# A change to a kernel

A Trainium2 kernel in raw Bass. Each change is traced through the code before it is run; then its result is given, and at the end why.

## The inputs

The reference program's inputs, by name, type and shape:

~~~text
x: float32 [4, 2048, 512]
ctx_1024: float32 [4, 77, 512]
L0_xattn_Wq: float32 [512, 512]
L0_xattn_Wo: float32 [512, 512]
L0_ffn_clip_x: float32 [1]
L0_ffn_clip_down: float32 [1]
L0_ffn_w_gate: float32 [1408, 512]
L0_ffn_w_up: float32 [1408, 512]
L0_ffn_w_down: float32 [512, 1408]
~~~

## The kernel

This version passes the check below. Parts that the changes do not touch are left out, as marked.

~~~python
from contextlib import ExitStack
import numpy as np
import concourse.bass as bass
from concourse import mybir
P = 128
F32 = mybir.dt.float32
F32R = mybir.dt.float32r
BF16 = mybir.dt.bfloat16
I8 = mybir.dt.int8
ACT = mybir.ActivationFunctionType
ALU = mybir.AluOpType
AX = mybir.AxisListType
RMAX = bass.bass_isa.ReduceOp.max
BATCH, SEQ, D = 4, 2048, 512
KEYS = 77
HEADS = 16
DH = D // HEADS
INNER = 1408
EPS = 1e-5
QMAX = 127.0
KT = D // P
HG = P // DH
GROUPS = D // P
TOK = 512
TT = TOK // P
BLOCKS = BATCH * SEQ // TOK
BPB = SEQ // TOK
TILES = BLOCKS * TT
IT = INNER // P
SM_SCALE = float(DH) ** -0.5
HELD_FROM = 11
STEPS = 4 * BLOCKS
assert GROUPS == 4 and TT == 4 and BPB % 2 == 0 and BLOCKS % 2 == 0 and HELD_FROM % 2 == 1
def held(b, p):
    if b is None or b < HELD_FROM:
        return p
    return 2 + b - HELD_FROM if b < BLOCKS - 1 else HELD_FROM % 2
HELD = [(HELD_FROM - 1, (HELD_FROM - 1) % 2), (BLOCKS - 1, held(BLOCKS - 1, 1))] + [
    (b, held(b, b % 2)) for b in range(HELD_FROM, BLOCKS - 1)]
NH = len(HELD)
ORDER = [b for b, _ in HELD] + list(range(BLOCKS - NH))
BUFFER = [HELD[k % NH][1] for k in range(BLOCKS)]
def after(eng, sem, n, cap=STEPS):
    if isinstance(n, int):
        if n <= 0:
            return
        n = min(n, cap)
    eng.wait_ge(sem, n)
class Chain:
    def __init__(self, eng, sem):
        self.eng, self.sem, self.n, self.base = eng, sem, 0, 0
    def step(self, ins):
        ins.then_inc(self.sem, 1)
        self.n += 1
        self.eng.wait_ge(self.sem, self.base + self.n)
    def enter_loop(self, u, per_turn):
        self.before, self.per = self.base + self.n, per_turn
        self.base, self.n = u * per_turn + self.before, 0
    def leave_loop(self, turns):
        assert self.n == self.per, self.n
        self.base, self.n = self.before + turns * self.per, 0
def xattn_ffn(nc, x, xT_all, ctxT, WqT, WoT, clip_x, clip_down, w_gate, w_up, w_down, ident, headmask, negsel, out):
    dram = lambda n, s, dt: nc.dram_tensor(n, s, dt, kind="Internal").ap()
# ... lines 64 to 72 left out
    with ExitStack() as top:
        keep = lambda n, s, dt=F32: top.enter_context(nc.sbuf_tensor(n, s, dt))
        sem = lambda n: top.enter_context(nc.semaphore(n))
        id32 = keep("id32", [P, P])
        id16 = keep("id16", [P, P], BF16)
        wscale = keep("wscale", [P, 2 * IT])
        dscale = keep("dscale", [P, D])
        sig = keep("sig", [P, 2])
        mom = keep("mom", [P, BLOCKS, TT, 4])
        xlnv, xr0, xrt, xrs, xlo, xhi = (keep("x_" + n, [P, TILES]) for n in ("lnv", "r0", "rt", "rs", "lo", "hi"))
        clip = keep("x_clip", [P, 1])
        spread = (xlnv, xr0, xrt, xrs, xlo, xhi, clip)
# ... lines 85 to 89 left out
        with ExitStack() as ffn:
            keep2 = lambda n, s, dt=F32: ffn.enter_context(nc.sbuf_tensor(n, s, dt))
# ... lines 92 to 98 left out
        with ExitStack() as ffn:
            keep2 = lambda n, s, dt=F32: ffn.enter_context(nc.sbuf_tensor(n, s, dt))
            keep2("n_gu", [P, 2 * IT, KT, P], BF16)
            hc8 = keep2("c_c8", [P, 2, IT, TOK], I8)
        with ExitStack() as early:
            keep1 = lambda n, s, dt=F32: early.enter_context(nc.sbuf_tensor(n, s, dt))
# ... lines 105 to 108 left out
            attend(nc, x_t, x_k, ctxT, WqT, WoT, clip_x, clip_down, w_gate, w_up, w_down, ident, headmask, negsel,
                   x1_d, gu_d, dn_d, dsc_d, rs_d, id32, id16, wscale, dscale, sig, mom, spread, xT, wq, xs, xt32,
                   gu, x1, dn, x1_out, x1_in, gu_in, dn_in, ds_in)
        with ExitStack() as ffn:
            keep2 = lambda n, s, dt=F32: ffn.enter_context(nc.sbuf_tensor(n, s, dt))
# ... lines 114 to 116 left out
            expand(nc, x1_d, h_d, gu, c8, sg, x1, h, hmax, mom, spread, sig, wscale, id32, id16, x1_out, x1_in, gu_in)
            contract(nc, h_d, x1_d, out_t, gu, dn, hc8, y, h, x1, hmax, sig, dscale, id32, dn_in, ds_in)
class Item:
    def __init__(self, n):
        self.n, self.block, self.g = n, n // GROUPS, n % GROUPS
        self.par, self.batch, self.ring = self.block % 2, self.block // BPB, n % RINGQ
RINGQ = 7
RINGS, RINGX = 4, 4
SQ = 32
STAT_LAGS = ((9, 0, TT), (8, TT, 2 * TT), (9, 2 * TT, 3 * TT), (11, 3 * TT, STEPS))
class Step:
    def __init__(self, i):
        self.i, self.raw = i, i % 2
        self.down = i >= 2 * IT
        self.row, c = divmod(i - 2 * IT, 2 * DCH) if self.down else (i, 0)
        self.measured = not self.down or c < DCH
        self.coded = not self.down or c >= DCH
        self.c = c % DCH if self.down else 0
        self.width = min(D, INNER - D * self.c) if self.down else D
        self.last = not self.down or c == DCH - 1
        self.code = i if not self.down else 2 * IT + DCH * self.row + self.c
        self.scale = i if not self.down else 2 * IT + self.row
        self.ring = self.code % 2
DCH = -(-INNER // D)
WSTEPS = 2 * IT + 2 * DCH * KT
WCODES = 2 * IT + DCH * KT
WROWS = 2 * IT + KT
GU_CHUNKS = ((0, 4), (4, 8), (8, IT))
W_FIRST = 4
WARM_LOADS, WARM_LEFT, WARM_MAX, WARM_CODES, WARM_TILE, WARM_TURNED, WARM_END, WARM_DOWN = 8, 8, 4, 8, 1, 3, 7, 7
def attend(nc, x_t, x_k, ctxT, WqT, WoT, clip_x, clip_down, w_gate, w_up, w_down, ident, headmask, negsel,
           x1_d, gu_d, dn_d, dsc_d, rs_d, id32, id16, wscale, dscale, sig, mom, spread, xT, wq, xs, xt32,
           gu, x1, dn, x1_out, x1_in, gu_in, dn_in, ds_in):
    PER = GROUPS * BPB
    NK = BATCH * KEYS
    xlnv, xr0, xrt, xrs, xlo, xhi, clip = spread
    m4 = mom[:].rearrange("p b t m -> p (b t) m")
    FRONT = slice(0, TILES - TT)
    mean, var, top, low = (m4[:, FRONT, k] for k in range(4))
    with ExitStack() as st:
        sb = lambda n, s, dt=F32: st.enter_context(nc.sbuf_tensor(n, s, dt))
        ps = lambda n, s, dt=F32: st.enter_context(nc.psum_tensor(n, s, dt))
        sem = lambda n: st.enter_context(nc.semaphore(n))
        wo = sb("a_wo", [P, 2, KT, D], F32R)
        xr = sb("a_xr", [P, TT, D])
        with ExitStack() as pro:
            wc32 = pro.enter_context(nc.sbuf_tensor("p_wc32", [P, KT, D], F32))
        qT = sb("a_qT", [P, RINGQ, 2, TOK], F32R)
        with ExitStack() as pro:
            tmp = lambda n, s, dt=F32: pro.enter_context(nc.sbuf_tensor(n, s, dt))
# ... lines 167 to 190 left out
        with ExitStack() as pro:
            wo32 = pro.enter_context(nc.sbuf_tensor("p_wo32", [P, KT, D], F32))
# ... lines 193 to 211 left out
        S = ps("a_S", [P, 4, 512])
        Q = ps("a_Q", [P, 512])
        O = ps("a_O", [P, 512])
        A = ps("a_A", [P, 512])
        DN = ps("a_DN", [P, 512])
# ... lines 217 to 227 left out
        xl_own, xr0_rdy, k32_rdy = sem("a_xl_own"), sem("a_xr0_rdy"), sem("a_k32_rdy")
        w_measured, w_scaled, w_coded, w_cast = (sem("w_" + n) for n in ("measured", "scaled", "coded", "cast"))
        (w_in, c_in, cx_lo, wo_hi, wo_lo, consts, mx_zero, statted, r0_rdy, rs_rdy, rs_out, r_turned, rsb_rdy,
         xT_h, xT_l, q_done, q_scaled, qT_h, qT_l, scored, m_scored, maxed, m_turned, mT_rdy, exped,
# ... lines 232 to 238 left out
        FIRST = -9
        SLOTS = range(FIRST, STEPS + 9)
        def at(k, lag):
            return Item(k + lag) if 0 <= k + lag < STEPS else None
        def measured_at(k):
            return [Item(k + lag) for lag, lo, hi in STAT_LAGS if lo <= k + lag < hi]
        turn_of = {n.n: i for i, n in enumerate(n for k in SLOTS for n in measured_at(k))}
        def xs_turn(n):
            return turn_of[n.n] - TT
        def block_measured(b):
            return 1 + max(turn_of[TT * b + g] for g in range(TT))
        def row_stored_at(k):
            n = at(k, 6) if k == 2 else at(k, 7)
            return n if n and n.g == 0 and n.block > 1 and (n.block == 2) == (k == 2) else None
        def q_bank(n):
            return (Q, O, DN)[n] if n < 3 else O if n == 4 else Q
        Q_FREE = (0, 0, 0, 1, 2, 4)
        def maxima_at(k):
            return {-3: (), -2: (0,), -1: (1, 2)}.get(k, (k + 3,))
        def projection(n):
            return O[:] if n.block < BLOCKS - 1 else S[:, n.g]
        def weight(i):
            return Step(i) if 0 <= i < WSTEPS else None
        def v_bank(b):
            return (A, DN)[b % 2]
        with nc.Block() as block:
            @block.sync
            def _(sp):
# ... lines 267 to 294 left out
                def turn_weight(w):
                    sp.wait_ge(w_cast, w.code + 1)
                    after(sp, w_out[w.ring], 16 * (w.code // 2), 1 << 30)
                    sp.dma_start_transpose(wT[:, w.ring, 0:w.width // P], wb[:, w.ring, 0:w.width]).then_inc(w_turned[w.ring], 16)
                def store_weight(w):
                    sp.wait_ge(w_turned[w.ring], 16 * (w.code // 2 + 1))
                    dst = dn_d[w.row, :, D * w.c:D * w.c + w.width] if w.down else gu_d[w.i]
                    sp.dma_start(dst, wT[:, w.ring, 0:w.width // P].rearrange("p k n -> p (k n)")).then_inc(w_out[w.ring], 16)
                for k in SLOTS:
                    if (n := at(k, -5)) and n.block > 0:
# ... lines 305 to 329 left out
                    if k == W_FIRST + WSTEPS + 8:
                        sp.wait_ge(ds_out, 16 * (P // SQ))
                        sp.dma_start(dscale[:], dsc_d.rearrange("(o r) p -> o (r p)", o=1).to_broadcast([P, D])).then_inc(ds_in, 16)
                        for r in range(2):
                            sp.wait_ge(w_out[r], 16 * (WCODES // 2))
# ... lines 335 to 355 left out
                    if c == 5:
                        sp.wait_ge(xT_l, STEPS)
                        sp.wait_ge(statted, STEPS)
                        sp.dma_start(dn[:].rearrange("p r k n -> p r (k n)"), dn_d.rearrange("r p n -> p r n")).then_inc(dn_in, 16)
            @block.gpsimd
            def _(pool):
                nc.gpsimd.memset(allones[:], 1.0).then_inc(consts, 1)
                nc.gpsimd.memset(epsb[:], EPS).then_inc(consts, 1)
                pool.wait_ge(cx_in, 16)
                pool.wait_ge(p_hi, 2)
                nc.gpsimd.tensor_tensor(cx[:, 1].rearrange("p k n -> p (k n)"), cx32[:].rearrange("p k n -> p (k n)"),
                                        cx[:, 0].rearrange("p k n -> p (k n)").bitcast(F32), ALU.subtract).then_inc(cx_lo, 1)
                def spread_k(b, j):
                    nc.gpsimd.tensor_scalar(kbd[:, b % 2, :, j], kt[:, b, 0].bitcast(F32), hmask[:, j:j + 1], None,
                                            ALU.mult).then_inc(kbd_rdy, 1)
                for k in SLOTS:
                    if (n := at(k, -3)):
                        pool.wait_ge(aT_h, n.n + 1)
                        nc.gpsimd.tensor_tensor(aT[:, n.par, 1, n.g], att[:], aT[:, n.par, 0, n.g].bitcast(F32),
                                                ALU.subtract).then_inc(aT_l, 1)
                    if (n := at(k, 8)):
                        pool.wait_ge(xT_h, n.n + 1)
                        nc.gpsimd.tensor_tensor(xT[:, n.par, 1, n.g], xt32[:, n.n % RINGX], xT[:, n.par, 0, n.g].bitcast(F32),
                                                ALU.subtract).then_inc(xT_l, 1)
                    if (n := at(k, 4)):
                        pool.wait_ge(qT_h, n.n + 1)
                        nc.gpsimd.tensor_tensor(qT[:, n.ring, 1], q32[:], qT[:, n.ring, 0].bitcast(F32), ALU.subtract).then_inc(qT_l, 1)
                    if k == -5:
                        nc.gpsimd.memset(mx[:], 0.0).then_inc(mx_zero, 1)
                        nc.gpsimd.memset(ones[:], 1.0).then_inc(consts, 1)
                        pool.wait_ge(c_in, 16)
                        nc.gpsimd.tensor_copy(negw[:], neg[:].unsqueeze(2).to_broadcast([P, GROUPS, KEYS])).then_inc(consts, 1)
                        pool.wait_ge(mask_in, 16)
                        pool.wait_ge(k_hi, GROUPS)
                        for j in range(HG):
                            spread_k(0, j)
                    if 0 <= k < KT:
                        pool.wait_ge(wo_hi, k + 1)
                        nc.gpsimd.tensor_tensor(wo[:, 1, k], wo32[:, k], wo[:, 0, k].bitcast(F32), ALU.subtract).then_inc(wo_lo, 1)
                    b, j = k // PER + 1, k % PER - 4
                    if 0 <= j < HG and 1 <= b < BATCH:
                        after(pool, m_scored, PER * (b - 1))
                        spread_k(b, j)
                    if k == 8:
                        nc.gpsimd.tensor_copy(id16[:], id32[:])
                    if (w := weight(k - W_FIRST - 2)) and w.coded:
                        pool.wait_ge(w_coded, w.code + 1)
                        after(pool, w_turned[w.ring], 16 * (w.code // 2), 1 << 30)
                        nc.gpsimd.tensor_copy(wb[:, w.ring, 0:w.width], wc[:, w.ring, 0:w.width]).then_inc(w_cast, 1)
            @block.scalar
            def _(act):
                nc.scalar.preload_act_table_set("natural_log_exp_and_others")
                def split_wq(n):
                    act.wait_ge(wq_in[n], 16)
                    nc.scalar.activation(wr[:, 0, 2 * n:2 * n + 2], wq32[:, 2 * n:2 * n + 2], ACT.Copy).then_inc(p_hi, 1)
                def root(b):
                    act.wait_ge(statted, block_measured(b))
                    nc.scalar.activation(lnv[:], mv[:, b % 2, :, 1], ACT.Ln, bias=epsb[:, 0:1]).then_inc(own_a, 1)
                    act.wait_ge(own_a, b + 1)
                    nc.scalar.activation(r0[:], lnv[:], ACT.Exp, scale=-0.5).then_inc(r0_rdy, 1)
                def copy_v(b):
                    act.wait_ge(v_done, b + 1)
                    nc.scalar.activation(v[:, b], v_bank(b)[0:KEYS], ACT.Copy).then_inc(v_rdy, 1)
# ... lines 419 to 422 left out
                for k in SLOTS:
# ... lines 424 to 457 left out
                    if (n := at(k, 4)):
                        after(act, scored, n.n - RINGQ + 1)
                        act.wait_ge(q_scaled, n.n + 1)
                        nc.scalar.activation(qT[:, n.ring, 0], q32[:], ACT.Copy).then_inc(qT_h, 1)
                    if k == -1:
                        for b in range(BATCH):
# ... lines 464 to 472 left out
                    if (w := weight(k - W_FIRST - 1)) and w.coded:
                        act.wait_ge(w_raw_in[w.raw], 16 * (w.i // 2 + 1))
                        act.wait_ge(w_scaled, w.scale + 1)
                        after(act, w_cast, w.code - 1)
                        nc.scalar.activation(wc[:, w.ring, 0:w.width], wraw[:, w.raw, 0:w.width], ACT.Copy,
                                             scale=winv[:, w.scale:w.scale + 1]).then_inc(w_coded, 1)
            @block.vector
            def _(dve):
# ... lines 481 to 485 left out
                def measure(w):
                    dve.wait_ge(w_raw_in[w.raw], 16 * (w.i // 2 + 1))
                    col = slice(w.scale, w.scale + 1)
                    top = dmax[:, w.c:w.c + 1] if w.down else wmax[:, col]
                    nc.vector.tensor_reduce(top, wraw[:, w.raw, 0:w.width], AX.X, ALU.max, apply_absolute_value=True).then_inc(w_measured, 1)
                    if w.last:
                        dve.wait_ge(w_measured, 2 * IT + DCH * w.row + w.c + 1 if w.down else w.i + 1)
                        if w.down:
                            own.step(nc.vector.tensor_reduce(wmax[:, col], dmax[:], AX.X, ALU.max))
                        sc = dsc[:, w.row:w.row + 1] if w.down else wscale[:, col]
                        own.step(nc.vector.tensor_scalar(sc, wmax[:, col], 1.0 / QMAX, None, ALU.mult))
                        nc.vector.reciprocal(winv[:, col], sc).then_inc(w_scaled, 1)
                for k in SLOTS:
                    if k == FIRST:
# ... lines 500 to 502 left out
                        for j in range(KT):
                            nc.vector.scalar_tensor_tensor(out=wc32[:, j], in0=A[:], scalar=-1.0 / D, in1=wq32[:, j],
                                                           op0=ALU.mult, op1=ALU.add).then_inc(centred, 1)
                        for n in range(2):
                            dve.wait_ge(wc_hi, n + 1)
# ... lines 508 to 519 left out
                    if k == -2:
                        dve.wait_ge(esig_rdy, 1)
                        own.step(nc.vector.tensor_scalar(esig[:], esig[:], 1.0, None, ALU.add))
                        own.step(nc.vector.reciprocal(sig[:], esig[:]))
                    done = at(k, -3)
                    if done:
                        dve.wait_ge(rcp_rdy, done.n + 1)
                        dve.wait_ge(valued, done.n + 1)
                        after(dve, aT_l, done.n)
                        nc.vector.tensor_tensor(att[:], A[:], rcp[:], ALU.mult).then_inc(att_rdy, 1)
                    for n in measured_at(k):
                        i = turn_of[n.n]
# ... lines 532 to 541 left out
                    if (n := at(k, -8)):
                        t = xr[:, n.g]
                        dve.wait_ge(x1_rdy, n.n + 1)
                        own.step(nc.vector.bn_stats(bst1[:], t))
                        nc.vector.tensor_reduce(mom[:, n.block, n.g, 3:4], t, AX.X, ALU.min)
                        nc.vector.bn_aggr(mom[:, n.block, n.g, 0:2], bst1[:]).then_inc(mom_rdy, 1)
                    if k == STEPS + 3:
# ... lines 549 to 554 left out
                        own.step(nc.vector.scalar_tensor_tensor(out=xrt[:, FRONT], in0=var, scalar=EPS, in1=xr0[:, FRONT],
                                                                op0=ALU.add, op1=ALU.mult))
                        own.step(nc.vector.scalar_tensor_tensor(out=xrt[:, FRONT], in0=xrt[:, FRONT], scalar=-0.5, in1=xr0[:, FRONT],
                                                                op0=ALU.mult, op1=ALU.mult))
                        own.step(nc.vector.scalar_tensor_tensor(out=xrs[:, FRONT], in0=xrt[:, FRONT], scalar=1.5, in1=xr0[:, FRONT],
                                                                op0=ALU.add, op1=ALU.mult))
                        own.step(nc.vector.tensor_tensor(xhi[:, FRONT], xhi[:, FRONT], xrs[:, FRONT], ALU.mult))
                        own.step(nc.vector.tensor_scalar(xrs[:, FRONT], xrs[:, FRONT], clip[:, 0:1], QMAX, ALU.mult, ALU.mult))
                    if k % 4 == 1 and (n := at(k, -1)):
                        dve.wait_ge(m_turned, n.block + 1)
                        nc.vector.tensor_copy(mT[:], A[:]).then_inc(mT_rdy, 1)
                    if (n := at(k, 4)):
# ... lines 567 to 572 left out
                        if n.block > 1:
                            dve.wait_ge(rsb_in[n.par], 16 * (n.block // 2))
                        nc.vector.tensor_tensor(q32[:], q_bank(n.n)[:], rsb[:, n.par], ALU.mult).then_inc(q_scaled, 1)
                    for n in (Item(m) for m in maxima_at(k) if 0 <= m < STEPS):
                        dve.wait_ge(m_scored, n.n + 1)
# ... lines 578 to 582 left out
                    for n in measured_at(k):
# ... lines 584 to 589 left out
                        dve.wait_ge(r0_rdy, n.block + 1)
                        own.step(nc.vector.tensor_tensor(rt[:], r0[:], r0[:], ALU.mult))
                        own.step(nc.vector.scalar_tensor_tensor(out=rt[:], in0=mv[:, n.par, :, 1], scalar=EPS, in1=rt[:],
                                                                op0=ALU.add, op1=ALU.mult))
                        own.step(nc.vector.tensor_scalar(rt[:], rt[:], -0.5, 1.5, ALU.mult, ALU.add))
                        if n.block < 2:
                            nc.vector.tensor_tensor(rs[:, 0:TT], rt[:], r0[:], ALU.mult).then_inc(rs_rdy, 1)
                        else:
                            own.step(nc.vector.tensor_tensor(rs[:, 0:TT], rt[:], r0[:], ALU.mult))
                            nc.vector.transpose(rsT[:], rs[:]).then_inc(rs_rdy, 1)
                    if (w := weight(k - W_FIRST - 1)) and w.measured:
# ... lines 601 to 604 left out
                    if (n := at(k, -7)):
# ... lines 606 to 608 left out
                        nc.vector.memset(hold[:], 0.0)
                        nc.vector.tensor_tensor_reduce(t, projection(n), t, 1.0, -3.0e38, ALU.add, ALU.max,
                                                       mom[:, n.block, n.g, 2:3]).then_inc(x1_rdy, 1)
            @block.tensor
            def _(pe):
# ... lines 614 to 635 left out
                def project_v(b):
                    if b % 2 == 0:
                        pe.wait_ge(rsb_rdy, 1)
                    else:
                        pe.wait_ge(q_scaled, 3)
                    pe.wait_ge(k32_rdy, 1)
                    after(pe, v_rdy, b - 1)
                    for g in range(GROUPS):
                        mm = nc.tensor.transpose(v_bank(b)[0:KEYS, P * g:P * (g + 1)], k32[:, g, KEYS * b:KEYS * (b + 1)], id32[:])
                    mm.then_inc(v_done, 1)
                def turn_rs(b):
                    pe.wait_ge(centred, KT)
                    pe.wait_ge(id_in, 16)
                    pe.wait_ge(rs_rdy, b + 1)
                    after(pe, rsb_rdy, b)
                    if b == 1:
                        pe.wait_ge(v_rdy, BATCH)
                    for t in range(TT):
                        mm = nc.tensor.transpose(A[:, P * t:P * (t + 1)], rs[:, t:t + 1].to_broadcast([P, P]), id32[:])
                    mm.then_inc(r_turned, 1)
                def maximum(n):
                    if n:
                        after(pe, exped, n.n - 4)
                        after(pe, maxed, n.n)
                        if n.n % PER == 0:
                            pe.wait_ge(kbd_rdy, HG * (n.batch + 1))
                            pe.wait_ge(k_lo, GROUPS)
                        pe.wait_ge(qT_h, n.n + 1)
                        for t in range(TT):
                            mm = nc.tensor.matmul(S[:, t, 0:HG * KEYS], qT[:, n.ring, 0, P * t:P * (t + 1)],
                                                  kbd[:, n.batch % 2, n.g].rearrange("p h k -> p (h k)"), start=True, stop=True)
                        mm.then_inc(m_scored, 1)
# ... lines 668 to 680 left out
                for k in SLOTS:
                    now = at(k, -2)
                    if now:
# ... lines 684 to 690 left out
                        for kp, qp in ((0, 0), (0, 1), (1, 0)):
                            for h in range(HG):
                                rows = slice(DH * h, DH * (h + 1))
                                nc.tensor.matmul(S[0:KEYS, h], kt[rows, now.batch, kp, now.g], qT[rows, now.ring, qp],
                                                 start=(kp + qp == 0), stop=False)
                        for h in range(HG):
# ... lines 697 to 755 left out
def expand(nc, x1_d, h_d, gu, c8, sg, x1, h, hmax, mom, spread, sig, wscale, id32, id16, x1_out, x1_in, gu_in):
    GU = 3
    with ExitStack() as st:
        sb = lambda n, s, dt=F32: st.enter_context(nc.sbuf_tensor(n, s, dt))
        ps = lambda n, s, dt=F32: st.enter_context(nc.psum_tensor(n, s, dt))
        sem = lambda n: st.enter_context(nc.semaphore(n))
        lnv, r0, rt, rs, lo, hi, clip = spread
        REST = slice(TILES - TT, TILES)
        xmul = sb("x_mul", [P, TILES])
        xadd = sb("x_add", [P, TILES])
        gus = sb("x_gus", [P, 2 * IT])
        tmax, gmax, sx, inv, epsb = (sb("x_" + n, [P, 1]) for n in ("tmax", "gmax", "sx", "inv", "epsb"))
# ... lines 768 to 770 left out
        G = ps("e_G", [P, GU, TOK])
        U = ps("e_U", [P, GU, TOK])
        T = ps("e_T", [P, 2, 2 * TOK], BF16)
# ... lines 774 to 779 left out
        CHUNKS = GU_CHUNKS
        m4 = mom[:].rearrange("p b t m -> p (b t) m")
        mean, var, top, low = (m4[:, :, k] for k in range(4))
        def bank_before(t):
            return GU if t >= GU else (IT - max(s for s in range(IT) if s % GU == t % GU)) + t
        def run(engine, blk):
            for b in range(BLOCKS):
                blk(b // 2, b % 2)
        def number(u, p):
            return 2 * u + p if isinstance(u, int) else None
        def more(u, p):
            return number(u, p) != BLOCKS - 1
        def place(u, p):
            return held(number(u, p), p)
        with nc.Block() as block:
            @block.sync
            def _(sp):
                def turn(u, p):
                    b = 2 * u + p
                    sp.wait_ge(cast, b)
                    after(sp, upped, (b - 1) * IT, 1 << 30)
                    for t in range(TT):
                        sp.dma_start_transpose(cT[:, p, :, P * t:P * (t + 1)], cb[:, p, t]).then_inc(cT_rdy[p], 16)
                def blk(u, p):
                    b = 2 * u + p
                    if number(u, p) is None or number(u, p) < BLOCKS - 2:
                        sp.wait_ge(coded, (b + 1) * TT)
                        for g in range(TT):
                            sp.wait_ge(x1_out[g], 16 * (b + 3))
                        sp.dma_start(x1[:, p], x1_d[b + 2]).then_inc(x1_in[p], 16)
                    for a, z in CHUNKS:
                        if number(u, p) < HELD_FROM - 1:
                            sp.wait_ge(h_rdy, b * IT + z)
                            sp.dma_start(h_d[b, :, TOK * a:TOK * z], h[:, p, a:z].rearrange("p t n -> p (t n)")).then_inc(h_out[p], 16)
                        if a == 0 and more(u, p):
                            turn(u + p, 1 - p)
                run(sp, blk)
                for p in range(2):
                    sp.wait_ge(coded, (BLOCKS - 1 + p) * TT)
                    sp.dma_start(x1[:, p], x1_d[ORDER[p]]).then_inc(x1_in[p], 16)
                for p in range(2):
                    sp.wait_ge(x1_in[p], 16 * (BLOCKS // 2 + 1))
                for p in range(2):
                    sp.wait_ge(h_out[p], 16 * len(CHUNKS) * ((HELD_FROM - 1) // 2))
            @block.scalar
            def _(act):
                def code(u, p, t):
                    b = 2 * u + p
                    if t == 0:
                        act.wait_ge(x1_in[p], 16 * (u + 1))
                        if b == 1:
                            act.wait_ge(s_scale, 2)
                        if b == 2:
                            act.wait_ge(first_turned, TT)
                        after(act, cT_rdy[p], 16 * TT * (u - 1 + p), 1 << 30)
                    nc.scalar.activation(c8[:, p, t], x1[:, p, t], ACT.Identity, bias=xadd[:, bass.ds(b * TT + t, 1)],
                                         scale=xmul[:, bass.ds(b * TT + t, 1)]).then_inc(coded, 1)
                    if t == TT - 1 and b > 0:
                        act.wait_ge(coded, (b + 1) * TT)
                        nc.scalar.activation(cb[:, p], c8[:, p], ACT.Copy).then_inc(cast, 1)
                def blk(u, p):
                    b = 2 * u + p
                    for t in range(IT):
                        act.wait_ge(gated, b * IT + t + 1)
                        s = (p * IT + t) % 2
                        after(act, h_rdy, b * IT + t - 1, 1 << 30)
                        if b + t == 0:
                            act.wait_ge(s_acc, 1)
                        nc.scalar.activation(sg[:, s], G[:, t % GU], ACT.Silu, scale=gus[:, t:t + 1]).then_inc(silued, 1)
                        if more(u, p) and 1 <= t <= TT:
                            code(u + p, 1 - p, t - 1)
                act.wait_ge(s_eps, 1)
                nc.scalar.activation(lnv[:, REST], var[:, REST], ACT.Ln, bias=epsb[:, 0:1]).then_inc(s_aown, 1)
                act.wait_ge(s_aown, 1)
                nc.scalar.activation(r0[:, REST], lnv[:, REST], ACT.Exp, scale=-0.5).then_inc(s_r0, 1)
                nc.scalar.preload_act_table_set("silu_and_others")
                act.wait_ge(s_scale, 1)
                for t in range(TT):
                    code(0, 0, t)
                act.wait_ge(first_turned, TT)
                for k in (1, 3):
                    nc.scalar.activation(cT[:, 0, k], T[:, k % 2, TOK * (k // 2):TOK * (k // 2 + 1)], ACT.Copy).then_inc(first_odd, 1)
                run(act, blk)
            @block.vector
            def _(dve):
# ... lines 865 to 870 left out
                own.step(nc.vector.scalar_tensor_tensor(out=rt[:, REST], in0=var[:, REST], scalar=EPS, in1=r0[:, REST],
                                                        op0=ALU.add, op1=ALU.mult))
                own.step(nc.vector.scalar_tensor_tensor(out=rt[:, REST], in0=rt[:, REST], scalar=-0.5, in1=r0[:, REST],
                                                        op0=ALU.mult, op1=ALU.mult))
                own.step(nc.vector.scalar_tensor_tensor(out=rs[:, REST], in0=rt[:, REST], scalar=1.5, in1=r0[:, REST],
                                                        op0=ALU.add, op1=ALU.mult))
                own.step(nc.vector.tensor_tensor(hi[:, REST], hi[:, REST], rs[:, REST], ALU.mult))
                nc.vector.tensor_reduce(tmax[:], hi[:], AX.X, ALU.max).then_inc(s_tmax, 1)
                own.step(nc.vector.tensor_scalar(rs[:, REST], rs[:, REST], clip[:, 0:1], QMAX, ALU.mult, ALU.mult))
                dve.wait_ge(s_gmax, 1)
                own.step(nc.vector.tensor_reduce(gmax[:], U[:, GU - 1, 0:P], AX.X, ALU.max))
                own.step(nc.vector.reciprocal(inv[:], gmax[:]))
                for a, z in ((0, TT), (TT, TILES)):
                    own.step(nc.vector.tensor_scalar(xmul[:, a:z], rs[:, a:z], inv[:, 0:1], None, ALU.mult))
                    nc.vector.scalar_tensor_tensor(out=xadd[:, a:z], in0=mean[:, a:z], scalar=-1.0, in1=xmul[:, a:z],
                                                   op0=ALU.mult, op1=ALU.mult).then_inc(s_scale, 1)
                own.step(nc.vector.tensor_scalar(sx[:], gmax[:], sig[:, 0:1], 1.0 / QMAX, ALU.mult, ALU.mult))
                own.step(nc.vector.tensor_scalar(gus[:], wscale[:], sx[:, 0:1], None, ALU.mult))
                nc.vector.memset(hm[:, 2], 0.0).then_inc(s_acc, 1)
                def late(b, t):
                    return b == BLOCKS - 1 and t == IT - 1
                def measure_h(b, p, t):
                    dve.wait_ge(h_rdy, b * IT + t + 1)
                    nc.vector.tensor_reduce(hm[:, p, t:t + 1], h[:, place(b // 2, p), t], AX.X, ALU.max, apply_absolute_value=True)
                def blk(u, p):
                    b = 2 * u + p
                    for t in range(IT):
# ... lines 898 to 908 left out
                        nc.vector.scalar_tensor_tensor(out=h[:, place(u, p), t], in0=U[:, t % GU], scalar=gus[:, IT + t:IT + t + 1],
                                                       in1=sg[:, s], op0=ALU.mult, op1=ALU.mult).then_inc(h_rdy, 1)
                        if t > 0 and not late(b, t):
                            measure_h(b, p, t - 1)
                    if b == BLOCKS - 1:
                        dve.wait_ge(h_rdy, b * IT + IT)
                        nc.vector.tensor_reduce(hm[:, p, IT - 1:IT], h[:, place(u, p), IT - 1], AX.X, ALU.max, apply_absolute_value=True)
                        return
                    dve.wait_ge(h_rdy, b * IT + IT)
                    nc.vector.tensor_reduce(hm[:, p, IT - 1:IT], h[:, place(u, p), IT - 1], AX.X, ALU.max,
# ... lines 919 to 923 left out
                    dve.wait_ge(coded, t + 1)
                    nc.vector.tensor_copy(cb[:, 0, t], c8[:, 0, t]).then_inc(first_cast, 1)
                dve.wait_ge(first_turned, TT)
                for k in (0, 2):
                    nc.vector.tensor_copy(cT[:, 0, k], T[:, k % 2, TOK * (k // 2):TOK * (k // 2 + 1)]).then_inc(first_even, 1)
                for g in range(TT):
                    dve.wait_ge(x1_out[g], 16 * BLOCKS)
                run(dve, blk)
            @block.tensor
            def _(pe):
                def blk(u, p):
                    b = 2 * u + p
                    after(pe, cT_rdy[p], 16 * TT * (u + p), 1 << 30)
                    for t in range(IT):
                        if number(u, p) == 0:
                            for n, (a, z) in enumerate(CHUNKS):
                                if t == a:
                                    pe.wait_ge(gu_in[n], 32)
                        n = b * IT + t - bank_before(t) + 1
                        after(pe, silued, n, 1 << 30)
                        for k in range(KT):
                            if b + t == 0:
                                pe.wait_ge(first_odd if k % 2 else first_even, k // 2 + 1)
                            mm = nc.tensor.matmul(G[:, t % GU], gu[:, t, k], cT[:, p, k], start=(k == 0), stop=(k == KT - 1))
                        mm.then_inc(gated, 1)
                        after(pe, h_rdy, n, 1 << 30)
                        for k in range(KT):
                            mm = nc.tensor.matmul(U[:, t % GU], gu[:, IT + t, k], cT[:, p, k],
                                                  start=(k == 0), stop=(k == KT - 1))
                        mm.then_inc(upped, 1)
                def warm(n):
                    for _ in range(n):
                        nc.tensor.matmul(G[:, GU - 1], gu[:, 0, 0], gu[:, 0].rearrange("p k n -> p (k n)"), start=True, stop=True)
                pe.wait_ge(gu_in[0], 32)
                warm(WARM_MAX)
                pe.wait_ge(s_tmax, 1)
                nc.tensor.transpose(U[:, GU - 1, 0:P], tmax[:].to_broadcast([P, P]), id32[:]).then_inc(s_gmax, 1)
                warm(WARM_CODES)
                for t in range(TT):
                    pe.wait_ge(first_cast, t + 1)
                    for k in range(KT):
                        mm = nc.tensor.transpose(T[:, k % 2, TOK * (k // 2) + P * t:TOK * (k // 2) + P * (t + 1)],
                                                 cb[:, 0, t, P * k:P * (k + 1)], id16[:])
                    mm.then_inc(first_turned, 1)
                    warm(WARM_TILE if t < TT - 1 else WARM_TURNED)
                run(pe, blk)
                pe.wait_ge(h_rdy, BLOCKS * IT - 2)
                warm(WARM_END)
def contract(nc, h_d, x1_d, out_t, gu, dn, c8, y, h, x1, hmax, sig, dscale, id32, dn_in, ds_in):
    with ExitStack() as st:
        sb = lambda n, s, dt=F32: st.enter_context(nc.sbuf_tensor(n, s, dt))
        ps = lambda n, s, dt=F32: st.enter_context(nc.psum_tensor(n, s, dt))
        sem = lambda n: st.enter_context(nc.semaphore(n))
        tmax, gmax, sh = (sb("h_" + n, [P, 1]) for n in ("tmax", "gmax", "sh"))
        hinv = sb("h_inv", [P, 1])
        dns = sb("h_dns", [P, D])
        cb = gu[:].rearrange("p t k n -> p (t k n)").rearrange("p (b t n) -> p b t n", b=2, t=IT)
        z = sb("c_z", [P, 2, TT, D])
        Y = ps("c_Y", [P, 2 * TT, D])
        s_tmax, s_gmax, s_hinv, s_own = (sem("h_" + n) for n in ("tmax", "gmax", "hinv", "own"))
        h_in = [[sem(f"c_h_in{n}{b}") for b in range(NH)] for n in range(2)]
        x1_in = [sem(f"c_x1_in{r}") for r in range(4)]
        y_out = [sem(f"c_y_out{r}") for r in range(4)]
        last_out = sem("c_last_out")
        coded, cast, downed, scaled, added, last_added = (sem("c_" + n) for n in (
            "coded", "cast", "downed", "scaled", "added", "last_added"))
        CH = ((0, 6), (6, IT))
        FIRST_CH = ((0, 1), (1, 2), (2, 4), (4, 6), (6, 8), (8, IT))
        LAST = BLOCKS - 1
        def pieces(k):
            return FIRST_CH if k == 0 else CH
        def upto(k, tile):
            return sum(len(pieces(b)) for b in range(k)) + sum(hi <= tile for _, hi in pieces(k))
        HALF = D // 2
        def half(e):
            return Y[:, TT * (LAST % 2) + TT - 1, 0:HALF] if e == 0 else Y[:, TT - TT * (LAST % 2), 0:HALF]
        def ring(k):
            return x1[:, k % 4] if k % 4 < 2 else z[:, k % 4 - 2]
        with nc.Block() as block:
            @block.sync
            def _(sp):
                def load_x1(k):
                    sp.dma_start(ring(k), x1_d[ORDER[k]]).then_inc(x1_in[k % 4], 16)
                load_x1(2)
                load_x1(3)
                for k in range(BLOCKS + 1):
                    if k >= 2:
                        sp.wait_ge(added, (k - 1) * TT)
                        sp.dma_start(out_t[ORDER[k - 2]], ring(k - 2)).then_inc(y_out[(k - 2) % 4], 16)
                    if 3 <= k < LAST:
                        sp.wait_ge(y_out[(k - 3) % 4], 16 * ((k - 3) // 4 + 1))
                        load_x1(k + 1)
                for t in range(TT - 1):
                    sp.wait_ge(last_added, t + 1)
                    sp.dma_start(out_t[ORDER[LAST], :, t], ring(LAST)[:, t]).then_inc(last_out, 16)
                for e in range(2):
                    cols = slice(HALF * e, HALF * (e + 1))
                    sp.wait_ge(last_added, TT + e)
                    sp.dma_start(out_t[ORDER[LAST], :, TT - 1, cols], ring(LAST)[:, TT - 1, cols]).then_inc(last_out, 16)
                for r in range(4):
                    sp.wait_ge(y_out[r], 16 * len(range(r, LAST, 4)))
                sp.wait_ge(last_out, 16 * (TT + 1))
            def residual_in(eng, k):
                if k >= 2:
                    eng.wait_ge(x1_in[k % 4], 16 * (k // 4 + (k % 4 >= 2)))
            @block.gpsimd
            def _(pool):
                for k in range(LAST):
                    residual_in(pool, k)
                    for t in range(TT):
                        i = k * TT + t
                        pool.wait_ge(scaled, i + 1)
                        nc.gpsimd.tensor_tensor(ring(k)[:, t], ring(k)[:, t], y[:, i % 2], ALU.add).then_inc(added, 1)
            @block.scalar
            def _(act):
                def load_h(k, n):
                    a, e = CH[n]
                    act.wait_ge(coded, upto(k, e))
                    nc.scalar.dma_start(h[:, BUFFER[k], a:e].rearrange("p t n -> p (t n)"),
                                        h_d[ORDER[k + NH], :, TOK * a:TOK * e]).then_inc(h_in[n][k % NH], 16)
                act.wait_ge(s_hinv, 1)
                for k in range(BLOCKS):
                    if k >= 2:
                        act.wait_ge(cast, upto(k - 2, IT))
                    n = 0
                    for lo, hi in pieces(k):
                        if k >= NH:
                            act.wait_ge(h_in[CH.index((lo, hi))][k % NH], 16 * (k // NH))
                        nc.scalar.activation(c8[:, k % 2, lo:hi], h[:, BUFFER[k], lo:hi], ACT.Copy, scale=hinv[:, 0:1]).then_inc(coded, 1)
                        if k < BLOCKS - NH and lo >= CH[n][1]:
                            load_h(k, n)
                            n += 1
                    if k < BLOCKS - NH:
                        load_h(k, n)
            @block.vector
            def _(dve):
                own = Chain(dve, s_own)
                def to_bf16(k):
                    after(dve, downed, (k - 1) * TT, 1 << 30)
                    for lo, hi in pieces(k):
                        dve.wait_ge(coded, upto(k, hi))
                        nc.vector.tensor_copy(cb[:, k % 2, lo:hi], c8[:, k % 2, lo:hi]).then_inc(cast, 1)
                def scale(k):
                    for t in range(TT):
                        i = k * TT + t
                        if k == LAST and t == TT - 1:
                            break
                        after(dve, added, min(i - 1, LAST * TT), 1 << 30)
                        dve.wait_ge(downed, i + 1)
                        nc.vector.tensor_tensor(y[:, i % 2], Y[:, TT * (k % 2) + t], dns[:], ALU.mult).then_inc(scaled, 1)
                        if k == LAST:
                            dve.wait_ge(scaled, i + 1)
                            if t == 0:
                                residual_in(dve, k)
                            nc.vector.tensor_tensor(ring(k)[:, t], ring(k)[:, t], y[:, i % 2], ALU.add).then_inc(last_added, 1)
                            dve.wait_ge(last_added, t + 1)
                    if k == LAST:
                        t = TT - 1
                        for e in range(2):
                            i = k * TT + t + e
                            cols = slice(HALF * e, HALF * (e + 1))
                            dve.wait_ge(downed, i + 1)
                            nc.vector.tensor_tensor(y[:, 1, cols], half(e), dns[:, cols], ALU.mult).then_inc(scaled, 1)
                            dve.wait_ge(scaled, i + 1)
                            nc.vector.tensor_tensor(ring(k)[:, t, cols], ring(k)[:, t, cols], y[:, 1, cols], ALU.add).then_inc(last_added, 1)
                            dve.wait_ge(last_added, t + e + 1)
                nc.vector.tensor_reduce(tmax[:], hmax[:].rearrange("p a t -> p (a t)"), AX.X, ALU.max).then_inc(s_tmax, 1)
                dve.wait_ge(s_gmax, 1)
                own.step(nc.vector.tensor_reduce(gmax[:], Y[:, 2 * TT - 1, 0:P], AX.X, ALU.max))
                dve.wait_ge(ds_in, 16)
                own.step(nc.vector.tensor_scalar(sh[:], gmax[:], sig[:, 1:2], 1.0 / QMAX, ALU.mult, ALU.mult))
                nc.vector.reciprocal(hinv[:], sh[:]).then_inc(s_hinv, 1)
                own.step(nc.vector.tensor_scalar(dns[:], dscale[:], sh[:, 0:1], None, ALU.mult))
                to_bf16(0)
                for k in range(BLOCKS):
                    if k < LAST:
                        to_bf16(k + 1)
                    scale(k)
            @block.tensor
            def _(pe):
                pe.wait_ge(s_tmax, 1)
                nc.tensor.transpose(Y[:, 2 * TT - 1, 0:P], tmax[:].to_broadcast([P, P]), id32[:]).then_inc(s_gmax, 1)
                pe.wait_ge(dn_in, 16)
                for _ in range(WARM_DOWN):
                    nc.tensor.matmul(Y[:, 2 * TT - 2], dn[:, 0, 0], dn[:, :, 0], start=True, stop=True)
                pe.wait_ge(s_hinv, 1)
                for j in range(IT):
                    pe.wait_ge(cast, upto(0, max(hi for lo, hi in FIRST_CH if lo <= j)))
                    for t in range(TT):
                        mm = nc.tensor.matmul(Y[:, t], cb[:, 0, j, P * t:P * (t + 1)], dn[:, :, j],
                                              start=(j == 0), stop=(j == IT - 1))
                        if j == IT - 1:
                            mm.then_inc(downed, 1)
                for k in range(1, BLOCKS):
                    for t in range(TT):
                        after(pe, scaled, (k - 2) * TT + t + 1, 1 << 30)
                        if k == LAST and t == TT - 1:
                            for e in range(2):
                                if e == 1:
                                    pe.wait_ge(scaled, (LAST - 1) * TT + 1)
                                for j in range(IT):
                                    mm = nc.tensor.matmul(half(e), cb[:, k % 2, j, P * t:P * (t + 1)], dn[:, 2 * e:2 * e + 2, j],
                                                          start=(j == 0), stop=(j == IT - 1))
                                mm.then_inc(downed, 1)
                            break
                        for j in range(IT):
                            if t == 0:
                                pe.wait_ge(cast, upto(k, CH[j >= CH[0][1]][1]))
                            mm = nc.tensor.matmul(Y[:, TT * (k % 2) + t], cb[:, k % 2, j, P * t:P * (t + 1)], dn[:, :, j],
                                                  start=(j == 0), stop=(j == IT - 1))
                        mm.then_inc(downed, 1)
def kernel(x, ctx_1024, L0_xattn_Wq, L0_xattn_Wo, L0_ffn_clip_x, L0_ffn_clip_down, L0_ffn_w_gate, L0_ffn_w_up, L0_ffn_w_down):
    import concourse.bacc as bacc
    from concourse.bass_utils import run_bass_kernel_spmd
    WqT = np.asarray(L0_xattn_Wq).T
    headmask = np.repeat(np.eye(HG, dtype=np.float32), DH, axis=0)
    negsel = np.tile(np.eye(DH, GROUPS, dtype=np.float32) * -1.0, (HG, 1))
    arrays = {
        "x": x, "xT": np.asarray(x).reshape(BLOCKS, P, TT, D).transpose(3, 0, 2, 1).reshape(D, BATCH * SEQ), "ctxT": np.asarray(ctx_1024).reshape(BATCH * KEYS, D).T, "WqT": WqT,
        "WoT": np.asarray(L0_xattn_Wo).T, "clip_x": L0_ffn_clip_x, "clip_down": L0_ffn_clip_down,
        "w_gate": L0_ffn_w_gate, "w_up": L0_ffn_w_up, "w_down": L0_ffn_w_down,
        "ident": np.eye(P, dtype=np.float32), "headmask": headmask, "negsel": negsel,
    }
    arrays = {"in_" + n: np.ascontiguousarray(a) for n, a in arrays.items()}
    nc = bacc.Bacc("TRN2", target_bir_lowering=False, num_devices=1, dynamic_dma_scratch_size=2048)
    args = [nc.dram_tensor(n, a.shape, mybir.dt.from_np(a.dtype), kind="ExternalInput").ap() for n, a in arrays.items()]
    args.append(nc.dram_tensor("out_0", (BATCH, SEQ, D), F32, kind="ExternalOutput").ap())
    xattn_ffn(nc, *args)
    r = run_bass_kernel_spmd(nc, [arrays], core_ids=[0])
    return r.results[0]["out_0"]
~~~

## The check

Each version is built for the chip and then run in the instruction-level simulator with its race detector on. The run must end, and the outputs must be finite and agree with the reference within bounds. A version can fail by a data race, a semaphore race, a deadlock, NaN or inf, wrong values, a read of memory that it has not written, or a refusal by the build. The simulator fills memory that was never written with NaN and refuses most reads of bytes that still belong to an earlier tile.

## Change 1, to the kernel above

~~~diff
--- before.py
+++ after.py
@@ -976,9 +976,9 @@
         sem = lambda n: st.enter_context(nc.semaphore(n))
         tmax, gmax, sh = (sb("h_" + n, [P, 1]) for n in ("tmax", "gmax", "sh"))
         hinv = sb("h_inv", [P, 1])
-        dns = sb("h_dns", [P, D])
         cb = gu[:].rearrange("p t k n -> p (t k n)").rearrange("p (b t n) -> p b t n", b=2, t=IT)
         z = sb("c_z", [P, 2, TT, D])
+        y2 = sb("c_y2", [P, 2, D])
         Y = ps("c_Y", [P, 2 * TT, D])
         s_tmax, s_gmax, s_hinv, s_own = (sem("h_" + n) for n in ("tmax", "gmax", "hinv", "own"))
         h_in = [[sem(f"c_h_in{n}{b}") for b in range(NH)] for n in range(2)]
@@ -997,6 +997,8 @@
         HALF = D // 2
         def half(e):
             return Y[:, TT * (LAST % 2) + TT - 1, 0:HALF] if e == 0 else Y[:, TT - TT * (LAST % 2), 0:HALF]
+        def stage(i):
+            return y[:, i % 4] if i % 4 < 2 else y2[:, i % 4 - 2]
         def ring(k):
             return x1[:, k % 4] if k % 4 < 2 else z[:, k % 4 - 2]
         with nc.Block() as block:
@@ -1033,7 +1035,7 @@
                     for t in range(TT):
                         i = k * TT + t
                         pool.wait_ge(scaled, i + 1)
-                        nc.gpsimd.tensor_tensor(ring(k)[:, t], ring(k)[:, t], y[:, i % 2], ALU.add).then_inc(added, 1)
+                        nc.gpsimd.tensor_tensor(ring(k)[:, t], ring(k)[:, t], stage(i), ALU.add).then_inc(added, 1)
             @block.scalar
             def _(act):
                 def load_h(k, n):
@@ -1068,14 +1070,14 @@
                         i = k * TT + t
                         if k == LAST and t == TT - 1:
                             break
-                        after(dve, added, min(i - 1, LAST * TT), 1 << 30)
+                        after(dve, added, min(i - 3, LAST * TT), 1 << 30)
                         dve.wait_ge(downed, i + 1)
-                        nc.vector.tensor_tensor(y[:, i % 2], Y[:, TT * (k % 2) + t], dns[:], ALU.mult).then_inc(scaled, 1)
+                        nc.vector.tensor_tensor(stage(i), Y[:, TT * (k % 2) + t], dscale[:], ALU.mult).then_inc(scaled, 1)
                         if k == LAST:
                             dve.wait_ge(scaled, i + 1)
                             if t == 0:
                                 residual_in(dve, k)
-                            nc.vector.tensor_tensor(ring(k)[:, t], ring(k)[:, t], y[:, i % 2], ALU.add).then_inc(last_added, 1)
+                            nc.vector.tensor_tensor(ring(k)[:, t], ring(k)[:, t], stage(i), ALU.add).then_inc(last_added, 1)
                             dve.wait_ge(last_added, t + 1)
                     if k == LAST:
                         t = TT - 1
@@ -1083,9 +1085,9 @@
                             i = k * TT + t + e
                             cols = slice(HALF * e, HALF * (e + 1))
                             dve.wait_ge(downed, i + 1)
-                            nc.vector.tensor_tensor(y[:, 1, cols], half(e), dns[:, cols], ALU.mult).then_inc(scaled, 1)
+                            nc.vector.tensor_tensor(stage(TILES - 1)[:, cols], half(e), dscale[:, cols], ALU.mult).then_inc(scaled, 1)
                             dve.wait_ge(scaled, i + 1)
-                            nc.vector.tensor_tensor(ring(k)[:, t, cols], ring(k)[:, t, cols], y[:, 1, cols], ALU.add).then_inc(last_added, 1)
+                            nc.vector.tensor_tensor(ring(k)[:, t, cols], ring(k)[:, t, cols], stage(TILES - 1)[:, cols], ALU.add).then_inc(last_added, 1)
                             dve.wait_ge(last_added, t + e + 1)
                 nc.vector.tensor_reduce(tmax[:], hmax[:].rearrange("p a t -> p (a t)"), AX.X, ALU.max).then_inc(s_tmax, 1)
                 dve.wait_ge(s_gmax, 1)
@@ -1093,7 +1095,7 @@
                 dve.wait_ge(ds_in, 16)
                 own.step(nc.vector.tensor_scalar(sh[:], gmax[:], sig[:, 1:2], 1.0 / QMAX, ALU.mult, ALU.mult))
                 nc.vector.reciprocal(hinv[:], sh[:]).then_inc(s_hinv, 1)
-                own.step(nc.vector.tensor_scalar(dns[:], dscale[:], sh[:, 0:1], None, ALU.mult))
+                own.step(nc.vector.tensor_scalar(dscale[:], dscale[:], sh[:, 0:1], None, ALU.mult))
                 to_bf16(0)
                 for k in range(BLOCKS):
                     if k < LAST:
~~~

### Trace

1. The diff, hunk by hunk.
   - Hunk 1 removes `dns` ([P, 512] F32, 2048 B per partition) and adds `y2` ([P, 2, 512] F32, 4096 B).
   - Hunk 2 adds `stage(i)`: slots 0 and 1 are `y[:, 0..1]`, slots 2 and 3 are `y2[:, 0..1]`.
   - Hunk 3 makes the GpSimd add read `stage(i)`.
   - Hunk 4 lowers the vector wait on `added` from `i - 1` to `i - 3`, writes `stage(i)`, multiplies by `dscale`, and makes the last block's add read `stage(i)`.
   - Hunk 5 makes the two half-tiles of the last tile use `stage(TILES - 1)` and `dscale[:, cols]`.
   - Hunk 6 scales `dscale` in place by `sh`.

2. Space: the growth is 2048 B per partition. The allocations of `gu`, `x1`, `h`, `dn`, `y`, `hmax` are partly left out, so only inferred sizes are available.
   - Resident tensors padded to 32 B: 512 + 256 + 96 + 2048 + 32 + 1024 + 1536 + 32 = 5536.
   - `gu` 22528, `hc8` 11264, six `h` buffers if F32 at 22528 each = 135168, `x1` 16384, `dn` 11264, `y` 4096, `hmax` about 160.
   - Local to `contract`: `z` 16384, `y2` 4096, four small tensors 128.
   - The sum is 227008. The limit is 224 KiB less the 2048 B that `dynamic_dma_scratch_size` names, 227328 if that is the whole reserve. It fits by 320 B on these inferred sizes. A refusal stays a small open possibility, because the deciding allocations are left out.

3. Is `dscale` ready and still raw when it is scaled? Its writer is the DMA that increments `ds_in`. The vector queue has `dve.wait_ge(ds_in, 16)` before `sh` is computed, and the new instruction follows that. It reads and writes the same elements at the same positions, so there is no shifted overlap. The `sh` operand is fenced by `own.step`, which waits on the chain's semaphore. The later multiplies read `dscale` after the in-place `own.step` has waited too. The Trainium skill's Vector engine page says the drain does not make a same-engine read-after-write safe. No other printed line in `contract` reads raw `dscale`. `reciprocal` reads `sh`, which nothing here alters.

4. Operand legality. `stage(i)` is SBUF, 128 partitions by 512. The vector multiply has one PSUM input, `Y`, and one SBUF input. The GpSimd add has SBUF operands only. The half-tile forms slice 256 columns on both sides. `y2` is first written by the multiply at i = 2 before the add that waits for `scaled >= 3`, so no unwritten slot is read.

5. Reuse of slots in ordinary blocks. The writer of tile i follows tile i - 4 in the same slot, whose GpSimd add is increment number i - 3 of `added`.
   - i = 0 to 3: `after` returns at once for 0 or less; the slots are fresh.
   - i = 4: slot 0, waits for 1, so the add of tile 0 has completed.
   - i = 30: slot 2, previous tile 26, waits for 27, exactly the add of tile 26.
   - i = 59: slot 3 (`y2[:, 1]`), previous tile 55, waits for 56.
   Every increment of `added` comes from the one GpSimd loop, so 27 increments denote the first 27 adds. These reuses are closed by `after(dve, added, min(i - 3, LAST * TT), ...)`.

6. Last block, k = 15, t = 0 to 2. Here `LAST * TT` = 60.
   - i = 60: waits for 57, slot 0, previous tile 56: covered.
   - i = 61: waits for 58, slot 1, previous tile 57: covered.
   - i = 62: waits for 59, slot 2, previous tile 58: covered.
   The cap of 60 never bites now. In the old code i = 61 waited for `min(60, 60)` = 60, the complete set of GpSimd adds.

7. Last tile, t = 3. The loop takes `if k == LAST and t == TT - 1: break` before reaching the `after` line, so i = 63 has no wait on `added`. The half-tile code writes `stage(TILES - 1)` = `stage(63)`. Since 63 % 4 = 3, that is `y2[:, 1]`. Its previous user is tile 59, written at k = 14, t = 3, and read by GpSimd in `tensor_tensor(ring(14)[:, 3], ring(14)[:, 3], stage(59), ALU.add)`. The completion of that read is `added = 60`. The largest value the vector queue has waited for is 59.

8. Does another wait imply `added = 60`?
   - `dve.wait_ge(downed, i + 1)` reaches back to TensorE. For the last tile TensorE waits for `scaled >= 13 * 4 + 3 + 1` = 56, and for e = 1 for `scaled >= 57`. `scaled` is incremented by the vector engine, not by GpSimd.
   - `residual_in(dve, 15)` waits for `x1_in[3] >= 64`. SP issues that load at k = 14, after `added >= 52` and `y_out[3]` for block 11. That gives 52 only.
   - `last_added` and `scaled` are increments of the vector engine itself.
   - The transfer of `cast` and `coded` involves ScalarE and the vector engine, with no wait on `added`.
   - SP waits for `added >= 60` at k = 16 to store block 14, but nothing on the vector queue waits on that store.
   No path remains from the GpSimd read of tile 59 to the vector write of tile 63.

9. The old code is checked for the same gap. It wrote `y[:, 1]` at i = 63, last read by GpSimd for tile 59. The wait for 60 at i = 61 came earlier on the vector queue and covered it. Loosening the wait removes that cover, while the half-tile path still has none of its own. The overlapping range is columns 0 to 255 of `y2[:, 1]` at e = 0, then 256 to 511 at e = 1. With a slow GpSimd add, the output of block 14's last tile would take block 15's staged values.

10. Remaining places. On the vector queue, the last block's adds wait for `scaled >= i + 1` before reading, and each is followed by a wait on `last_added`. Bank reuse in `Y` is governed by `scaled` and is unchanged. Looser waits on `added` add no dependency, so no cycle arises. `ring(k)` reloads depend on SP's `added` and `y_out` waits, also unchanged.

11. Weighing. The certain finding is the unordered pair: the GpSimd read of `y2[:, 1]` for tile 59 and the vector write of it for tile 63. The timing gap of several vector operations may keep the values right in a given run, but no semaphore orders the pair, and a race detector that follows ordering should report it. The space total is the only other risk and appears to fit. The forecast is a data race.

Verdict before the run: it fails with a data race (chance of passing: 6 in 100).

### Result

The version failed with a data race.

~~~text
RaceCondition: Single-core race (core 0)
WRITE(c_y2) without proper synchronization with prior op READ(c_y2) which is Pool instruction #318, but this WRITE is only synchronized with Pool instructions through #317.
Prior Instruction I-13371 :  PL TensorTensor wait:S[c_scaled]>=60 out=[dt.float32@c_z_set+1536:[[4096, 128], [1, 512]]] in=[dt.float32@c_z_set+1536:[[4096, 128], [1, 512]], dt.float32@c_y2_set+512:[[1024, 128], [1, 512]]] op=AluOpType.add  update:S[c_added]++1
Current Instruction I-13779 : DVE TensorTensor wait:S[c_downed]>=64 out=[dt.float32@c_y2_set+512:[[1024, 128], [1, 256]]] in=[dt.float32@c_Y_set+3584:[[4096, 128], [1, 256]], dt.float32@dscale_set:[[512, 128], [1, 256]]] op=AluOpType.mult  update:S[c_scaled]++1
~~~

## Trying a fix

Step 7 found this fault. Pool instruction #318 is the add of tile 59 (`c_scaled` >= 60), reading `y2[:, 1]`; I-13779 is the e = 0 half-tile multiply, synchronized only through #317. The repair supplies a vector wait for `added` = 60 before both halves.

~~~diff
--- before.py
+++ after.py
@@ -1082,4 +1082,5 @@
                     if k == LAST:
                         t = TT - 1
+                        dve.wait_ge(added, LAST * TT)
                         for e in range(2):
                             i = k * TT + t + e
~~~

The GpSimd loop makes exactly 60 increments of `added`, and the last needs only `scaled` >= 60 and an earlier residual load, both independent of the half-tiles. The wait therefore ends and orders tile 59's read before both writes of `y2[:, 1]`. The other slots are covered by `i - 3`. The build already accepted the space, and the in-place scaling of `dscale` is fenced. A second, hidden fault in left-out lines is a small risk. Chance of passing: 95 in 100.

The patched version passed the check.

The run confirms that the wait orders the add of tile 59 before both half-tile writes; the patched version was not run on a chip. The patch cures the fault, and 60 is exactly the count that the slot needs. It forbids only an overlap of that add with the half-tile operations behind the wait, the first of which writes the slot that the add reads; the four slots and the in-place `dscale` stay. The same wait could stand beside the half-tile `downed` wait.

## Why change 1 failed

The rule comes from the message: a write must be synchronized with another engine's prior read of the same bytes. Before the change the half-tile path wrote `y[:, 1]`, and the wait at i = 61, `min(60, 60)` = 60, covered its last Pool reader. A chip has the same hazard: the Trainium skill's architecture overview says that engines run in parallel and that unsynchronized access to the same memory is a real hazard. Harm needs a late Pool add.

The trace in hindsight. The forecast was right. Steps 7 and 8 decided it, and they hold. Step 9 also named the old cover at i = 61 correctly. Step 2 used inferred sizes for allocations that are left out; its sum of 227008 B recounts, and the doubt about space is settled, since the failing version built and ran to the race report and the patched version passed. Step 9's wrong output for block 14's last tile is a possible consequence that no run showed.

To carry over. When a ring is deepened and its reuse wait loosened, list each writer that leaves the loop before that wait, such as a split last tile, and check that some remaining wait still reaches its slot's previous reader; the old, tighter wait may have covered it from an earlier trip.
